# Schedule of the half-batch one-hot lookups of the eleventh small table in a DLRM tower kernel

A Trainium2 kernel in raw Bass, reviewed for correctness before it was run.

## The reference

~~~python
import numpy as np
import jax
import jax.numpy as jnp
def _softmax(x, axis=-1):
    return jax.nn.softmax(x, axis=axis)
def _gelu(x):
    return jax.nn.gelu(x, approximate=True)
def _silu(x):
    return jax.nn.silu(x)
def _sigmoid(x):
    return jax.nn.sigmoid(x)
def _layernorm(x, axis=-1, eps=1e-05):
    m = jnp.mean(x, axis=axis, keepdims=True)
    v = jnp.var(x, axis=axis, keepdims=True)
    return (x - m) / jnp.sqrt(v + eps)
def _scatter_add(tgt, idx, src, axis=0):
    return tgt.at[idx].add(src)
def _segment_sum(src, seg, n):
    return jax.ops.segment_sum(src, seg, n)
kernel_name = 'mk_dlrm_tower_d1_rec_r8_455df3'
def setup_inputs(seed: int=0):
    np.random.seed(seed)
    _w = jnp.asarray
    def _rec_inputs():
        import jax
        import jax.numpy as jnp
        _tk = jax.random.key(seed)
        dense_ctx = jax.random.normal(jax.random.fold_in(_tk, 190), (2048, 16), jnp.float32)
        ids = jnp.stack([jax.random.randint(jax.random.fold_in(_tk, 200 + f), (2048,), 0, v, jnp.int32) for f, v in enumerate([1000, 1250, 125000, 1250, 1250, 1000, 12500, 12500, 1000, 1250, 1250, 12500, 1000, 1250, 1000, 1000, 1250, 1000, 1250, 12500, 1250, 1000, 12500, 12500, 12500, 12500, 1250])], axis=1)
        tbl_0 = 0.05 * jax.random.normal(jax.random.fold_in(_tk, 500 + 0), (1000, 128), jnp.float32)
        tbl_1 = 0.05 * jax.random.normal(jax.random.fold_in(_tk, 500 + 1), (1250, 128), jnp.float32)
        tbl_2 = 0.05 * jax.random.normal(jax.random.fold_in(_tk, 500 + 2), (125000, 128), jnp.float32)
        tbl_3 = 0.05 * jax.random.normal(jax.random.fold_in(_tk, 500 + 3), (1250, 128), jnp.float32)
        tbl_4 = 0.05 * jax.random.normal(jax.random.fold_in(_tk, 500 + 4), (1250, 128), jnp.float32)
        tbl_5 = 0.05 * jax.random.normal(jax.random.fold_in(_tk, 500 + 5), (1000, 128), jnp.float32)
        tbl_6 = 0.05 * jax.random.normal(jax.random.fold_in(_tk, 500 + 6), (12500, 128), jnp.float32)
        tbl_7 = 0.05 * jax.random.normal(jax.random.fold_in(_tk, 500 + 7), (12500, 128), jnp.float32)
        tbl_8 = 0.05 * jax.random.normal(jax.random.fold_in(_tk, 500 + 8), (1000, 128), jnp.float32)
        tbl_9 = 0.05 * jax.random.normal(jax.random.fold_in(_tk, 500 + 9), (1250, 128), jnp.float32)
        tbl_10 = 0.05 * jax.random.normal(jax.random.fold_in(_tk, 500 + 10), (1250, 128), jnp.float32)
        tbl_11 = 0.05 * jax.random.normal(jax.random.fold_in(_tk, 500 + 11), (12500, 128), jnp.float32)
        tbl_12 = 0.05 * jax.random.normal(jax.random.fold_in(_tk, 500 + 12), (1000, 128), jnp.float32)
        tbl_13 = 0.05 * jax.random.normal(jax.random.fold_in(_tk, 500 + 13), (1250, 128), jnp.float32)
        tbl_14 = 0.05 * jax.random.normal(jax.random.fold_in(_tk, 500 + 14), (1000, 128), jnp.float32)
        tbl_15 = 0.05 * jax.random.normal(jax.random.fold_in(_tk, 500 + 15), (1000, 128), jnp.float32)
        tbl_16 = 0.05 * jax.random.normal(jax.random.fold_in(_tk, 500 + 16), (1250, 128), jnp.float32)
        tbl_17 = 0.05 * jax.random.normal(jax.random.fold_in(_tk, 500 + 17), (1000, 128), jnp.float32)
        tbl_18 = 0.05 * jax.random.normal(jax.random.fold_in(_tk, 500 + 18), (1250, 128), jnp.float32)
        tbl_19 = 0.05 * jax.random.normal(jax.random.fold_in(_tk, 500 + 19), (12500, 128), jnp.float32)
        tbl_20 = 0.05 * jax.random.normal(jax.random.fold_in(_tk, 500 + 20), (1250, 128), jnp.float32)
        tbl_21 = 0.05 * jax.random.normal(jax.random.fold_in(_tk, 500 + 21), (1000, 128), jnp.float32)
        tbl_22 = 0.05 * jax.random.normal(jax.random.fold_in(_tk, 500 + 22), (12500, 128), jnp.float32)
        tbl_23 = 0.05 * jax.random.normal(jax.random.fold_in(_tk, 500 + 23), (12500, 128), jnp.float32)
        tbl_24 = 0.05 * jax.random.normal(jax.random.fold_in(_tk, 500 + 24), (12500, 128), jnp.float32)
        tbl_25 = 0.05 * jax.random.normal(jax.random.fold_in(_tk, 500 + 25), (12500, 128), jnp.float32)
        tbl_26 = 0.05 * jax.random.normal(jax.random.fold_in(_tk, 500 + 26), (1250, 128), jnp.float32)
        _rk = jax.random.fold_in(_tk, 7)
        W_top1 = 0.0521996 * jax.random.normal(jax.random.fold_in(_tk, 801), (367, 512), jnp.float32)
        W_top2 = 0.0441942 * jax.random.normal(jax.random.fold_in(_tk, 802), (512, 256), jnp.float32)
        W_top3 = 0.0625 * jax.random.normal(jax.random.fold_in(_tk, 803), (256, 1), jnp.float32)
        b_top1 = jnp.zeros((512,), jnp.float32)
        b_top2 = jnp.zeros((256,), jnp.float32)
        return (dense_ctx, ids, tbl_0, tbl_1, tbl_2, tbl_3, tbl_4, tbl_5, tbl_6, tbl_7, tbl_8, tbl_9, tbl_10, tbl_11, tbl_12, tbl_13, tbl_14, tbl_15, tbl_16, tbl_17, tbl_18, tbl_19, tbl_20, tbl_21, tbl_22, tbl_23, tbl_24, tbl_25, tbl_26, W_top1, b_top1, W_top2, b_top2, W_top3)
    dense_ctx, ids, tbl_0, tbl_1, tbl_2, tbl_3, tbl_4, tbl_5, tbl_6, tbl_7, tbl_8, tbl_9, tbl_10, tbl_11, tbl_12, tbl_13, tbl_14, tbl_15, tbl_16, tbl_17, tbl_18, tbl_19, tbl_20, tbl_21, tbl_22, tbl_23, tbl_24, tbl_25, tbl_26, W_top1, b_top1, W_top2, b_top2, W_top3 = _rec_inputs()
    def _L0_rec_setup():
        import jax, jax.numpy as jnp
        import numpy as np
        def _tri_indices(num_feas):
            return np.array([i * num_feas + j for j in range(1, num_feas) for i in range(j)], dtype=np.int32)
        key = jax.random.key(seed)
        batch, num_feas, embed_dim = (2048, 27, 128)
        inputs = jax.random.normal(key, (batch, num_feas, embed_dim), dtype=jnp.float32)
        return {'inputs': inputs, 'num_feas': num_feas}
    _L0_rec_all = _L0_rec_setup()
    _L0_rec_in = {k: v for k, v in _L0_rec_all.items() if k in ()}
    del _L0_rec_all
    return {'dense_ctx': dense_ctx, 'ids': ids, 'tbl_0': tbl_0, 'tbl_1': tbl_1, 'tbl_2': tbl_2, 'tbl_3': tbl_3, 'tbl_4': tbl_4, 'tbl_5': tbl_5, 'tbl_6': tbl_6, 'tbl_7': tbl_7, 'tbl_8': tbl_8, 'tbl_9': tbl_9, 'tbl_10': tbl_10, 'tbl_11': tbl_11, 'tbl_12': tbl_12, 'tbl_13': tbl_13, 'tbl_14': tbl_14, 'tbl_15': tbl_15, 'tbl_16': tbl_16, 'tbl_17': tbl_17, 'tbl_18': tbl_18, 'tbl_19': tbl_19, 'tbl_20': tbl_20, 'tbl_21': tbl_21, 'tbl_22': tbl_22, 'tbl_23': tbl_23, 'tbl_24': tbl_24, 'tbl_25': tbl_25, 'tbl_26': tbl_26, 'W_top1': W_top1, 'b_top1': b_top1, 'W_top2': W_top2, 'b_top2': b_top2, 'W_top3': W_top3}
def reference(dense_ctx, ids, tbl_0, tbl_1, tbl_2, tbl_3, tbl_4, tbl_5, tbl_6, tbl_7, tbl_8, tbl_9, tbl_10, tbl_11, tbl_12, tbl_13, tbl_14, tbl_15, tbl_16, tbl_17, tbl_18, tbl_19, tbl_20, tbl_21, tbl_22, tbl_23, tbl_24, tbl_25, tbl_26, W_top1, b_top1, W_top2, b_top2, W_top3):
    import jax
    import jax.numpy as jnp
    def _L0_rec_ref(inputs, num_feas):
        import jax, jax.numpy as jnp
        import numpy as np
        def _tri_indices(num_feas):
            return np.array([i * num_feas + j for j in range(1, num_feas) for i in range(j)], dtype=np.int32)
        dot = jnp.einsum('bnd,bmd->bnm', inputs, inputs)
        idx = jnp.asarray(_tri_indices(num_feas))
        flat = dot.reshape(inputs.shape[0], num_feas * num_feas)
        return flat[:, idx]
    e = jnp.stack([tbl_0[ids[:, 0]], tbl_1[ids[:, 1]], tbl_2[ids[:, 2]], tbl_3[ids[:, 3]], tbl_4[ids[:, 4]], tbl_5[ids[:, 5]], tbl_6[ids[:, 6]], tbl_7[ids[:, 7]], tbl_8[ids[:, 8]], tbl_9[ids[:, 9]], tbl_10[ids[:, 10]], tbl_11[ids[:, 11]], tbl_12[ids[:, 12]], tbl_13[ids[:, 13]], tbl_14[ids[:, 14]], tbl_15[ids[:, 15]], tbl_16[ids[:, 16]], tbl_17[ids[:, 17]], tbl_18[ids[:, 18]], tbl_19[ids[:, 19]], tbl_20[ids[:, 20]], tbl_21[ids[:, 21]], tbl_22[ids[:, 22]], tbl_23[ids[:, 23]], tbl_24[ids[:, 24]], tbl_25[ids[:, 25]], tbl_26[ids[:, 26]]], axis=1)
    z = _L0_rec_ref(e, 27)
    z = z.reshape(z.shape[0], -1)
    h = jnp.concatenate([z, dense_ctx], axis=1)
    h = jnp.maximum(h @ W_top1 + b_top1, 0.0)
    h = jnp.maximum(h @ W_top2 + b_top2, 0.0)
    y = h @ W_top3
    return y
_drawn_inputs = setup_inputs
def setup_inputs(seed=0):
    import zlib
    import numpy as np
    out = dict(_drawn_inputs(seed))
    spreads = {'b_top1': (0.0, 0.1), 'b_top2': (0.0, 0.1)}
    factors = {}
    for name, (base, spread) in spreads.items():
        noise = np.random.default_rng([zlib.crc32(name.encode()), seed]).standard_normal(out[name].shape)
        drawn = base * np.exp(spread * noise) if base else spread * noise
        out[name] = jnp.asarray(drawn.astype(out[name].dtype))
    for name, factor in factors.items():
        out[name] = (out[name] * factor).astype(out[name].dtype)
    return out
~~~

## The kernel before

This version passed the check below.

~~~python
import concourse.bass as bass
from concourse import mybir
from contextlib import ExitStack
P = 128
BATCH = 2048
NF = 27
ST = 4
NS = BATCH // (ST * P)
TABLE_ROWS = [1000, 1250, 125000, 1250, 1250, 1000, 12500, 12500, 1000, 1250, 1250, 12500, 1000, 1250, 1000, 1000,
              1250, 1000, 1250, 12500, 1250, 1000, 12500, 12500, 12500, 12500, 1250]
HOT = [f for f in range(NF) if TABLE_ROWS[f] == 1000] + [26, 20]
HALF = 18
COLD = [f for f in range(NF) if f not in HOT and f != HALF] + [HALF]
SLOTS = COLD + HOT
NH, NC = len(HOT), len(COLD)
TABLES = HOT + [HALF]
NT = len(TABLES)
CR = 125
CHUNKS = [TABLE_ROWS[f] // CR for f in TABLES]
FROM = [sum(CHUNKS[:h]) for h in range(NT + 1)]
NCH = FROM[NH]
NX = CHUNKS[NH]
CH = max(CHUNKS)
KINDS = sorted(set(CHUNKS))
CR0 = 112
NDIST = (NF - 1) // 2
JC = 9
KC = NF // JC
KP = JC * NDIST
ND = 16
D0 = P - KP
D1 = ND - D0
KROWS = [P, KP + D1 + 1, KP]
H1, H2 = 512, 256
M1, M2 = H1 // P, H2 // P
SC = P // 2
WN = 2 * NF
SG = 32
BS = 8
NB_DOT = SG // BS
RP = NF - 1
SR = NF * RP + 1 + NDIST
TG = 4
NG = -(-NC // TG)
BACK = 3
NGX = (NC - 1) // TG
NR = 3
NI = 4
NO = 4
HALVES = [(0, 0), (0, 1)]
NB = 4
PLACE = [h % NB for h in range(NH)] + [3]
BEFORE = [max([g for g in range(h) if PLACE[g] == PLACE[h]], default=-1) for h in range(NT)]
LAG1 = 2
LAG2 = 3
STORED = 16 * (4 + 2)
FIRST_CHUNK, HALF_STEPS, TILE_STEPS, FIRST_TILE, BANK_STEPS, GATHER_STEPS = 1.3, 5, 23, 12, 2, 3
FIRST_LOOKUP, FIRST_GATHER, LANDING, LEAD = 15, 9, 5, 24
assert ST == 4 and LAG1 < LAG2 < ST and NCH % NO == 0 and NH % 2 == 0 and NX == 10 and NGX == BACK + 1 == NG - 1
def gathers(n, t):
    return NC - 1 if (n, t // 2) in HALVES else NC
def within_reach():
    begun, landed = {}, []
    step = FIRST_GATHER
    for k in range(NS * ST):
        for f in range(gathers(k // ST, k % ST)):
            begun.setdefault((k, f // TG), step)
            step += GATHER_STEPS
        landed.append(step + LANDING)
    chunks, banks = [], []
    step = FIRST_LOOKUP
    for n in range(NS):
        for c in range(NCH):
            step += 1 if n else FIRST_CHUNK
            chunks.append(step)
        for t in range(ST):
            if t % 2 == 0 and (n, t // 2) in HALVES:
                step += HALF_STEPS
            step = max(step, landed[ST * n + t]) + (FIRST_TILE if n == 0 and t < 2 else TILE_STEPS)
            banks += [step - BANK_STEPS * (NB_DOT - 1 - b) for b in range(NB_DOT)]
    return {at: [sum(done <= begin - LEAD for done in of) for of in (chunks, banks)] for at, begin in begun.items()}
def pair_rows():
    rows = []
    for j in range(NF):
        for d in range(1, NDIST + 1):
            if j + d < NF:
                of = j, j + d
            elif j < NF - 1:
                of = j + 1, j + d - RP
            else:
                of = 0, NDIST + d
            a, b = SLOTS[of[0]], SLOTS[of[1]]
            hi, lo = max(a, b), min(a, b)
            rows.append(hi * (hi - 1) // 2 + lo)
    return rows
def dlrm_tower(nc, x):
    fp32, f32r, i32 = mybir.dt.float32, mybir.dt.float32r, mybir.dt.int32
    ALU = mybir.AluOpType
    ACT = mybir.ActivationFunctionType
    with ExitStack() as ctx:
        def sb(name, shape, dt=fp32):
            return ctx.enter_context(nc.sbuf_tensor(name, shape, dt))
        def ps(name, shape):
            return ctx.enter_context(nc.psum_tensor(name, shape, fp32))
        def sem(name):
            return ctx.enter_context(nc.semaphore(name))
        eT = sb("eT", [P, 2, P // 2, NF + NH, 2])
        table_hi = sb("table_hi", [CR, FROM[NT], P], f32r)
        table_lo = sb("table_lo", [CR, FROM[NT], P], f32r)
        rows = [sb(f"rows{i}", [P, NC, P]) for i in range(NR)]
        hot_ids = [sb(f"hot_ids{i}", [P, ST * P], i32) for i in range(NI)]
        half_ids = sb("half_ids", [P, ST * P], i32)
        onehot = sb("onehot", [CR, NO, ST * P], f32r)
        row_number = sb("row_number", [P, len(KINDS), CH])
        cold_ids = sb("cold_ids", [P, NS * ST, NC], i32)
        ident = sb("ident", [P, P])
        dots = [sb(f"dots{i}", [P, WN, SG]) for i in range(2)]
        zT = [sb(f"zT{i}", [P, KC, P]) for i in range(2)]
        w1 = sb("w1", [P, KC, H1])
        w2 = sb("w2", [P, M1, H2])
        w3 = sb("w3", [P, M2])
        b2 = sb("b2", [P, M2])
        h1 = sb("h1", [P, M1, P])
        h2 = sb("h2", [P, M2, P])
        results = sb("results", [1, 2, P])
        y = [results[:, i, :] for i in range(2)]
        places = [dots[0][0:CR, :, :].rearrange("p i g -> p (i g)"), dots[1][0:CR, :, :].rearrange("p i g -> p (i g)"),
                  w2[0:CR, :, :].rearrange("p c n -> p (c n)"), w1[0:CR, :, :].rearrange("p c n -> p (c n)")]
        staging = [places[PLACE[h]][:, 0:CHUNKS[h] * P].rearrange("p (c d) -> p c d", d=P) for h in range(NT)]
        scratch = [nc.dram_tensor(f"dots_scratch{i}", (SR, P), fp32, kind="Internal").ap() for i in range(2)]
        ps_hot = [ps(f"ps_hot{i}", [P, ST * P]) for i in range(2)]
        ps_tr_h1 = ps("ps_tr_h1", [P, 3, 4, P])
        ps_dot_h2 = ps("ps_dot_h2", [P, 3, 4, P])
        apart = [bank.rearrange("p a c d -> p (a c) d")[0:CR] for bank in (ps_tr_h1, ps_dot_h2)]
        ps_tr = [ps_tr_h1[:, i] for i in range(2)]
        ps_dot = [ps_dot_h2[:, i].rearrange("p c d -> p (c d)") for i in range(2)]
        ps_h1 = ps_tr_h1[:, 2]
        ps_h2 = ps_dot_h2[:, 2]
        last_h1 = [ps_hot[0][:, 0:P], ps_hot[1][:, 0:P], ps_tr[0][:, 0, :], ps_tr[1][:, 0, :]]
        last_h2 = [ps_dot[0][:, 0:P], ps_h1[:, 0, :]]
        banks = [ps_hot[0], ps_hot[1], ps_dot[0], ps_dot[1]]
        cold_ids_ready = [sem(f"cold_ids_ready{part}") for part in range(2)]
        hot_ids_ready = [sem(f"hot_ids_ready{i}") for i in range(NI)]
        raw_ready = [sem(f"raw_ready{h}") for h in range(NT)]
        first_ready = [sem(f"first_ready{part}") for part in range(2)]
        w1_ready = sem("w1_ready")
        w2_ready = sem("w2_ready")
        w3_ready = sem("w3_ready")
        b2_ready = sem("b2_ready")
        dense_ready = [sem(f"dense_ready{i}") for i in range(2)]
        row_number_ready = sem("row_number_ready")
        ident_zero = sem("ident_zero")
        ident_ready = sem("ident_ready")
        cleared = sem("cleared")
        hi_ready = sem("hi_ready")
        hi_kept = sem("hi_kept")
        lo_ready = sem("lo_ready")
        onehot_ready = sem("onehot_ready")
        onehot_used = sem("onehot_used")
        half_ids_ready = sem("half_ids_ready")
        half_onehot_ready = sem("half_onehot_ready")
        half_onehot_used = sem("half_onehot_used")
        half_read = sem("half_read")
        hot_read = [sem(f"hot_read{i}") for i in range(2)]
        rows_ready = [[sem(f"rows_ready{t}_{part}") for part in range(2)] for t in range(ST)]
        transposed = [sem(f"transposed{t}") for t in range(ST)]
        tr_read = [sem(f"tr_read{i}") for i in range(2)]
        dot_done = sem("dot_done")
        dot_read = [sem(f"dot_read{i}") for i in range(2)]
        dots_stored = [sem(f"dots_stored{i}") for i in range(2)]
        z_ready = [sem(f"z_ready{i}") for i in range(2)]
        l1_done = sem("l1_done")
        h1_ready = sem("h1_ready")
        l2_done = sem("l2_done")
        h2_ready = sem("h2_ready")
        l3_done = sem("l3_done")
        l1_part_done = sem("l1_part_done")
        h1_part_ready = [sem(f"h1_part_ready{i}") for i in range(2)]
        l2_part_done = sem("l2_part_done")
        h2_part_ready = sem("h2_part_ready")
        y_ready = sem("y_ready")
        y_stored = [sem(f"y_stored{i}") for i in range(2)]
        z_last = [sem(f"z_last{c}") for c in range(KC)]
        sync_waited = sem("sync_waited")
        block = ctx.enter_context(nc.Block())
        def tile(n, t):
            return ST * n + t
        def uses(n, t):
            return (ST // 2) * n + t // 2
        def column0(t):
            return NH * (t // 2)
        def bank_reads(n, t, k):
            return 2 * tile(n, t) + k // 2
        def copy_products(copy, i, k):
            of = banks[k][0:SC + WN, 0:BS * WN].rearrange("p (g w) -> p w g", w=WN)
            return copy(dots[i][0:SC + WN, :, BS * k:BS * k + BS], of)
        def looked_up(n, c):
            return (n, c) in HALVES
        def halves_before(n, c):
            return sum(half < (n, c) for half in HALVES)
        def landed(n, t, part):
            return 16 * sum(gathers(m, t) - TG * BACK if part else TG * BACK for m in range(n + 1))
        def groups(n, t):
            return -(-gathers(n, t) // TG)
        def groups_through(n, t, g):
            return sum(groups(m, t) for m in range(n)) + g + 1
        def groups_before(n, t, g):
            return sum(groups(k // ST, k % ST) for k in range(tile(n, t))) + g
        def tr_pair(n, t, g):
            return groups_before(n, t, g) % 2
        def bank_uses(n, t, g):
            return groups_before(n, t, g) // 2
        def banks_through(n, t, pair):
            return (groups_before(n, t, groups(n, t)) + 1 - pair) // 2
        def hot_uses(n, h):
            return (NH // 2) * n + h // 2
        def ids_uses(n, h):
            return len(range(h % NI, NH, NI)) * n + h // NI
        def chunks(h):
            return range(FROM[h], FROM[h + 1])
        def parts(h):
            return 2 if h == 0 else 1
        def part_of(h, part):
            size = CHUNKS[h] // parts(h)
            return size * part, size * (part + 1)
        def splits(h, part=1):
            return part + 1 if h == 0 else h + 2
        def in_table(table, h, part):
            a, b = part_of(h, part)
            return table[:, FROM[h] + a:FROM[h] + b]
        def halves(n, c):
            return NX * halves_before(n, c)
        def behind(n, t, lag):
            return (n, t - lag) if t >= lag else (n - 1, ST + t - lag)
        LAST = [(NS - 1, t) for t in range(ST)]
        def group(n, t, g):
            return range(TG * g, min(TG * g + TG, gathers(n, t)))
        def load_table(engine, h, part=0):
            a, b = part_of(h, part)
            of = x["hot"][h].rearrange("(p c) d -> p c d", p=CR)
            for at in (slice(0, CR0), slice(CR0, CR)):
                engine.dma_start(staging[h][at, a:b], of[at, a:b])\
                      .then_inc(raw_ready[h] if h else first_ready[part], 16)
        def store_dots(engine, i, groups):
            for s in groups:
                c, b = s // 2, s % 2
                at = SC * c + b
                to = scratch[i][1:1 + NF * RP, SG * s:SG * s + SG].rearrange("(j i) g -> j i g", i=RP)
                engine.dma_start(to, dots[i][at:at + WN - 1:2, NF * b + 1:NF * b + NF, :]).then_inc(dots_stored[i], 16)
        def store_first(engine, i, b):
            to = scratch[i][1 + NF * RP:SR, :].rearrange("i (c b g) -> c b i g", b=2, g=SG)[:, b]
            engine.dma_start(to, dots[i][b:b + SC + 1:SC, NF * b + NF - NDIST:NF * b + NF, :])\
                  .then_inc(dots_stored[i], 16)
        def load_pairs(engine, i, c, signal):
            pairs = bass.AP(scratch[i].tensor, (JC * c * (RP + 1) + 1) * P, [[(RP + 1) * P, JC], [P, NDIST], [1, P]])
            engine.dma_start(zT[i][0:KP, c, :], pairs).then_inc(signal, 16)
        @block.sync
        def _(sp):
            def wait(signal, count):
                sp.wait_ge(signal, count)
                sp.sem_inc(sync_waited, 1)
            def load_hot_ids(n, h):
                ids = x["hot_ids"][h:h + 1, bass.ds(n * (ST * P), ST * P)].rearrange("a s -> (a s)")
                sp.dma_start(hot_ids[h % NI][:, :], ids.partition_broadcast(P))\
                  .then_inc(hot_ids_ready[h % NI], 16)
            def load_half_ids(n):
                ids = x["hot_ids"][NH:NH + 1, bass.ds(n * (ST * P), ST * P)].rearrange("a s -> (a s)")
                sp.dma_start(half_ids[:, :], ids.partition_broadcast(P)).then_inc(half_ids_ready, 16)
            def load_weights():
                sp.wait_ge(lo_ready, splits(NH))
                sp.wait_ge(hi_kept, NH)
                at = 0
                for c in range(KC):
                    k = KROWS[c] - (c == 1)
                    sp.dma_start(w1[0:k, c, :], x["w1"][at:at + k, :]).then_inc(w1_ready, 16)
                    at += k
                bias_row = w1[KROWS[1] - 1:KROWS[1], 1, :]
                sp.dma_start(bias_row, x["b1"].rearrange("(a n) -> a n", a=1)).then_inc(w1_ready, 16)
                with nc.allow_non_contiguous_dma(reason="256 weights onto the partitions, once"):
                    sp.dma_start(w3[:, :], x["w3"].rearrange("(m p) o -> p (m o)", p=P)).then_inc(w3_ready, 16)
                    sp.dma_start(b2[:, :], x["b2"].rearrange("(m p) -> p m", p=P)).then_inc(b2_ready, 16)
                sp.dma_start(w2[:, :, :], x["w2"].rearrange("(c p) n -> p c n", p=P)).then_inc(w2_ready, 16)
                sp.wait_ge(cleared, 2)
            def supertile(n, first=False, final=False):
                for h in range(NI, NH):
                    if first:
                        sp.wait_ge(lo_ready, splits(BEFORE[h]))
                        if BEFORE[h]:
                            sp.wait_ge(hi_kept, BEFORE[h])
                        load_table(sp, h)
                    wait(onehot_ready, NCH * n + FROM[h - NI + 1])
                    load_hot_ids(n, h)
                if first:
                    load_half_ids(0)
                    sp.dma_start(cold_ids[:, ST:, :], x["cold_ids"][:, ST:, :]).then_inc(cold_ids_ready[1], 16)
                    sp.wait_ge(lo_ready, splits(BEFORE[NH]))
                    sp.wait_ge(hi_kept, BEFORE[NH])
                    load_table(sp, NH)
                    load_weights()
                if not final:
                    wait(onehot_ready, NCH * (n + 1))
                for t in range(ST):
                    i = t % 2
                    end = final and t == ST - 1
                    samples = bass.ds(tile(n, t) * P, P)
                    wait(z_ready[i], 16 * KC * uses(n, t))
                    wait(dot_read[0], 2 * tile(n, t) + 2)
                    wait(dot_read[1], 2 * tile(n, t) + 2)
                    store_dots(sp, i, range(2) if end else range(4))
                    for b in range(1 if end else 2):
                        store_first(sp, i, b)
                    if not (first and t == 0):
                        wait(l1_done, tile(n, t) - 1)
                    sp.dma_start(zT[i][KP:P, 0, :], x["dense"][0:D0, samples]).then_inc(dense_ready[i], 16)
                    sp.dma_start(zT[i][KP:KP + D1, 1, :], x["dense"][D0:ND, samples]).then_inc(dense_ready[i], 16)
                    if not final:
                        load_hot_ids(n + 1, t)
                    if t == 2 and (looked_up(n + 1, 0) or looked_up(n + 1, 1)):
                        wait(half_onehot_ready, halves(n, 2))
                        load_half_ids(n + 1)
                    wait(dots_stored[i], STORED * (uses(n, t) + 1))
                    for c in range(KC):
                        if not end:
                            load_pairs(sp, i, c, z_ready[i])
                        elif c != 1:
                            load_pairs(sp, i, c, z_last[c])
            sp.dma_start(cold_ids[:, 0:ST, :], x["cold_ids"][:, 0:ST, :]).then_inc(cold_ids_ready[0], 16)
            load_hot_ids(0, 0)
            load_table(sp, 0, 1)
            load_hot_ids(0, 1)
            sp.wait_ge(first_ready[1], 32)
            load_table(sp, 2)
            load_hot_ids(0, 2)
            sp.wait_ge(raw_ready[1], 32)
            load_hot_ids(0, 3)
            supertile(0, first=True)
            for n in range(1, NS - 1):
                supertile(n)
            supertile(NS - 1, final=True)
            for i in range(2):
                sp.wait_ge(y_stored[i], 16 * (ST // 2) * NS)
                sp.wait_ge(dots_stored[i], STORED * (ST // 2) * NS)
        @block.gpsimd
        def _(pool):
            pool.iota(row_number[:, 0, :], pattern=[[1, CH]], base=0, channel_multiplier=KINDS[0],
                      allow_small_or_imprecise_dtypes=True).then_inc(row_number_ready, 1)
            pool.iota(row_number[:, 1, :], pattern=[[1, CH]], base=0, channel_multiplier=KINDS[1],
                      allow_small_or_imprecise_dtypes=True).then_inc(row_number_ready, 1)
            pool.memset(ident[:, :], 0.0).then_inc(ident_zero, 1)
            pool.wait_ge(ident_zero, 1)
            pool.affine_select(out=ident[:, :], in_=ident[:, :], compare_op=ALU.not_equal, fill=1.0, base=0,
                               pattern=[[-1, P]], channel_multiplier=1).then_inc(ident_ready, 1)
            reach = within_reach()
            chunks_done = banks_done = 0
            for k in range(NS * ST):
                n, t = k // ST, k % ST
                if k in (0, ST):
                    pool.wait_ge(cold_ids_ready[k // ST], 16)
                n0, t0 = (k - NR) // ST, (k - NR) % ST
                for f in range(gathers(n, t)):
                    g = f // TG
                    if f % TG == 0 and n0 >= 0 and g < groups(n0, t0):
                        pool.wait_ge(transposed[t0], groups_through(n0, t0, g))
                    if f % TG == 0 and reach[k, g][0] > chunks_done:
                        chunks_done = reach[k, g][0]
                        pool.wait_ge(onehot_used, chunks_done)
                    if f % TG == 0 and reach[k, g][1] > banks_done:
                        banks_done = reach[k, g][1]
                        pool.wait_ge(dot_done, banks_done)
                    pool.indirect_dma_start(
                        out=rows[k % NR][:, f, :], out_offset=None, in_=x["cold"][f][:, :],
                        in_offset=bass.IndirectOffsetOnAxis(ap=cold_ids[:, k, f:f + 1], axis=0),
                    ).then_inc(rows_ready[t][g // BACK], 16)
        @block.vector
        def _(dve):
            def split_low(h, part=0):
                a, b = part_of(h, part)
                dve.wait_ge(hi_ready, splits(h, part))
                high = apart[h % 2][:, 0:CHUNKS[h]] if h else in_table(table_hi, h, part)
                dve.tensor_tensor(in_table(table_lo, h, part), staging[h][:, a:b], high,
                                  ALU.subtract).then_inc(lo_ready, 1)
            def half_onehots(n, c, pairs):
                dve.wait_ge(half_ids_ready, 16 * len({m for m, _ in HALVES if m <= n}))
                for j in pairs:
                    if j < NO and (c == 0 or not looked_up(n, 0)):
                        dve.wait_ge(onehot_used, NCH * n + NCH - NO + j + 1)
                    elif j >= NO:
                        dve.wait_ge(half_onehot_used, halves(n, c) + 2 * (j - NO + 1))
                    elif j == 0:
                        dve.wait_ge(half_onehot_used, halves(n, c))
                    for b in range(2):
                        k = 2 * j + b
                        row = row_number[0:CR, KINDS.index(CHUNKS[NH]), k:k + 1]
                        dve.tensor_scalar(onehot[:, j % NO, 2 * P * b:2 * P * b + 2 * P],
                                          half_ids[0:CR, 2 * P * c:2 * P * c + 2 * P], row, None, ALU.is_equal)\
                           .then_inc(half_onehot_ready, 1)
            def supertile(n, first=False, final=False):
                if not first:
                    dve.wait_ge(half_onehot_used, halves(n, 0))
                for h in range(NH):
                    if first:
                        split_low(h)
                    dve.wait_ge(hot_ids_ready[h % NI], 16 * (ids_uses(n, h) + 1))
                    for c in chunks(h):
                        if first and h == 0 and c == part_of(0, 1)[0]:
                            split_low(0, 1)
                        if not (first and c < NO):
                            dve.wait_ge(onehot_used, NCH * n + c - NO + 1)
                        k = c - FROM[h]
                        row = row_number[0:CR, KINDS.index(CHUNKS[h]), k:k + 1]
                        dve.tensor_scalar(onehot[:, c % NO, :], hot_ids[h % NI][0:CR, :], row, None,
                                          ALU.is_equal).then_inc(onehot_ready, 1)
                if first:
                    split_low(NH)
                if looked_up(n, 0):
                    half_onehots(n, 0, range(NX // 2))
                for t in range(ST):
                    i = t % 2
                    for g in range(groups(n, t)):
                        if tr_pair(n, t, g) == 1:
                            f = group(n, t, g)
                            dve.wait_ge(transposed[t], groups_through(n, t, g))
                            if not (first and t == 0):
                                dve.wait_ge(dot_done, NB_DOT * (tile(n, t) - 1))
                            at = column0(t) + f[0]
                            dve.tensor_copy(eT[:, i, :, at:at + len(f), :],
                                            ps_tr[1][:, 0:len(f), :].rearrange("d f (q b) -> d q f b", b=2))\
                               .then_inc(tr_read[1], 1)
                    if looked_up(n, 1) and t == 1:
                        half_onehots(n, 1, range(NO))
                    dve.wait_ge(dots_stored[i], STORED * uses(n, t))
                    for k in (0, 2):
                        dve.wait_ge(dot_done, NB_DOT * tile(n, t) + k + 1)
                        copy_products(dve.tensor_copy, i, k).then_inc(dot_read[0], 1)
                    if looked_up(n, 1) and t == 1:
                        half_onehots(n, 1, range(NO, NX // 2))
            for i in range(2):
                dve.memset(zT[i][96:P, 1, :], 1.0).then_inc(cleared, 1)
            dve.wait_ge(row_number_ready, 2)
            supertile(0, first=True)
            for n in range(1, NS - 1):
                supertile(n)
            supertile(NS - 1, final=True)
            for m in range(2, M1):
                dve.wait_ge(l1_part_done, m + 1)
                dve.tensor_scalar(h1[:, m, :], last_h1[m], 0.0, None, ALU.max).then_inc(h1_part_ready[1], 1)
        @block.scalar
        def _(act):
            def split_high(h, part=0):
                a, b = part_of(h, part)
                act.wait_ge(raw_ready[h] if h else first_ready[part], 32)
                if h > 2:
                    act.wait_ge(lo_ready, splits(h - 2))
                if h:
                    act.copy(apart[h % 2][:, 0:CHUNKS[h]].bitcast(f32r), staging[h]).then_inc(hi_ready, 1)
                    act.copy(in_table(table_hi, h, part), staging[h][:, a:b]).then_inc(hi_kept, 1)
                else:
                    act.copy(in_table(table_hi, h, part), staging[h][:, a:b]).then_inc(hi_ready, 1)
            def half_out(n, c):
                act.wait_ge(half_onehot_used, halves(n, c) + NX)
                if c:
                    act.wait_ge(dot_done, NB_DOT * (tile(n, 1) + 1))
                at = column0(2 * c) + NC - 1
                act.copy(eT[:, :, :, at, :], ps_hot[0][:, 0:2 * P].rearrange("d (i q b) -> d i q b", i=2, b=2))\
                   .then_inc(half_read, 1)
            def hidden1(n, t):
                act.wait_ge(l1_done, tile(n, t) + 1)
                act.activation(h1[:, :, :], ps_h1[:, :, :], ACT.Relu).then_inc(h1_ready, 1)
            def hidden2(n, t):
                act.wait_ge(l2_done, tile(n, t) + 1)
                for m in range(M2):
                    act.activation(h2[:, m, :], ps_h2[:, m, :], ACT.Relu, bias=b2[:, m:m + 1]).then_inc(h2_ready, 1)
            def output(n, t, ending=False):
                act.wait_ge(l3_done, tile(n, t) + 1)
                if ending:
                    act.wait_ge(y_stored[t % 2], 16 * uses(n, t))
                elif not (isinstance(n, int) and tile(n, t) == 0):
                    before = behind(n, t, 1)
                    act.wait_ge(y_stored[before[1] % 2], 16 * (uses(*before) + 1))
                act.copy(y[t % 2], ps_h2[0:1, M2, :]).then_inc(y_ready, 1)
            def store_y(n, t):
                act.wait_ge(y_ready, tile(n, t) + 1)
                act.dma_start(x["y"][bass.ds(tile(n, t) * P, P), :].rearrange("s o -> o s"), y[t % 2])\
                   .then_inc(y_stored[t % 2], 16)
            def products_out(n, t):
                i = t % 2
                act.wait_ge(dots_stored[i], STORED * uses(n, t))
                for k in (1, 3):
                    act.wait_ge(dot_done, NB_DOT * tile(n, t) + k + 1)
                    copy_products(act.copy, i, k).then_inc(dot_read[1], 1)
            def transposed_out(n, t, g, first):
                f = group(n, t, g)
                act.wait_ge(transposed[t], groups_through(n, t, g))
                if not (first and t == 0):
                    act.wait_ge(dot_done, NB_DOT * (tile(n, t) - 1))
                at = column0(t) + f[0]
                act.copy(eT[:, t % 2, :, at:at + len(f), :],
                         ps_tr[0][:, 0:len(f), :].rearrange("d f (q b) -> d q f b", b=2)).then_inc(tr_read[0], 1)
            def supertile(n, first=False, final=False):
                if not first:
                    act.wait_ge(dot_done, NB_DOT * ST * n)
                for h in range(NH):
                    act.wait_ge(onehot_used, NCH * n + FROM[h + 1])
                    act.copy(eT[:, :, :, NC + h:NC + h + NH + 1:NH, :],
                             ps_hot[h % 2][:, :].rearrange("d (a i q b) -> d i q a b", a=2, i=2, b=2))\
                       .then_inc(hot_read[h % 2], 1)
                    if first and h + NB < NH:
                        split_high(h + NB)
                    if first and h == BEFORE[NH]:
                        split_high(NH)
                if looked_up(n, 0):
                    half_out(n, 0)
                for t in range(ST):
                    end = final and t == ST - 1
                    own = [g for g in range(groups(n, t)) if tr_pair(n, t, g) == 0]
                    for g in own:
                        if not (end and g >= BACK):
                            transposed_out(n, t, g, first)
                    if first and t == LAG2:
                        act.wait_ge(b2_ready, 16)
                    if not (first and t < LAG2):
                        hidden2(*behind(n, t, LAG2))
                    if not (first and t < LAG1):
                        hidden1(*behind(n, t, LAG1))
                    for g in own:
                        if end and g >= BACK:
                            transposed_out(n, t, g, first)
                    if not (first and t < LAG2):
                        output(*behind(n, t, LAG2))
                    products_out(n, t)
                    if looked_up(n, 1) and t == 1:
                        half_out(n, 1)
                    if not (first and t < LAG2):
                        store_y(*behind(n, t, LAG2))
            load_table(act, 0, 0)
            load_table(act, 1)
            split_high(0, 0)
            split_high(0, 1)
            load_table(act, 3)
            for h in range(1, NB):
                split_high(h)
            supertile(0, first=True)
            for n in range(1, NS - 1):
                supertile(n)
            supertile(NS - 1, final=True)
            act.wait_ge(dot_read[0], 2 * ST * NS)
            act.wait_ge(dot_read[1], 2 * ST * NS)
            act.wait_ge(z_ready[1], 16 * KC * uses(*LAST[ST - 1]))
            store_dots(act, 1, range(2, 4))
            store_first(act, 1, 1)
            hidden2(*LAST[1])
            hidden1(*LAST[2])
            output(*LAST[1])
            store_y(*LAST[1])
            act.wait_ge(dots_stored[1], STORED * (uses(*LAST[3]) + 1))
            load_pairs(act, 1, 1, z_last[1])
            hidden2(*LAST[2])
            output(*LAST[2], ending=True)
            store_y(*LAST[2])
            for m in range(2):
                act.wait_ge(l1_part_done, m + 1)
                act.activation(h1[:, m, :], last_h1[m], ACT.Relu).then_inc(h1_part_ready[0], 1)
            for m in range(M2):
                act.wait_ge(l2_part_done, m + 1)
                act.activation(h2[:, m, :], last_h2[m], ACT.Relu, bias=b2[:, m:m + 1]).then_inc(h2_part_ready, 1)
            output(*LAST[3], ending=True)
            store_y(*LAST[3])
        @block.tensor
        def _(pe):
            def lookups(n, first):
                for h in range(NH):
                    if first:
                        pe.wait_ge(lo_ready, splits(h, 0))
                        if h:
                            pe.wait_ge(hi_kept, h)
                    pe.wait_ge(hot_read[h % 2], hot_uses(n, h))
                    if h < 2 and not first:
                        pe.wait_ge(dot_read[h], bank_reads(n, 0, h) - 1)
                    for c in chunks(h):
                        if first and h == 0 and c == part_of(0, 1)[0]:
                            pe.wait_ge(lo_ready, splits(0, 1))
                        pe.wait_ge(onehot_ready, NCH * n + c + 1)
                        pe.matmul(ps_hot[h % 2][:, :], table_hi[:, c, :], onehot[:, c % NO, :],
                                  start=(c == FROM[h]), stop=False)
                        pe.matmul(ps_hot[h % 2][:, :], table_lo[:, c, :], onehot[:, c % NO, :],
                                  start=False, stop=(c == FROM[h + 1] - 1)).then_inc(onehot_used, 1)
            def half_lookup(n, c, first):
                if c == 0:
                    pe.wait_ge(hot_read[0], hot_uses(n, NH))
                    if first:
                        pe.wait_ge(lo_ready, splits(NH))
                        pe.wait_ge(hi_kept, NH)
                else:
                    pe.wait_ge(dot_read[0], 2 * tile(n, 1) + 1)
                for k in range(NX):
                    j, b = k // 2, k % 2
                    pe.wait_ge(half_onehot_ready, halves(n, c) + k + 1)
                    of = onehot[:, j % NO, 2 * P * b:2 * P * b + 2 * P]
                    pe.matmul(ps_hot[0][:, 0:2 * P], table_hi[:, FROM[NH] + k, :], of, start=(k == 0), stop=False)
                    pe.matmul(ps_hot[0][:, 0:2 * P], table_lo[:, FROM[NH] + k, :], of, start=False, stop=(k == NX - 1))\
                      .then_inc(half_onehot_used, 1)
            def transposes(n, t, g):
                if g in (0, BACK):
                    part = g // BACK
                    pe.wait_ge(rows_ready[t][part], landed(n, t, part))
                pair = tr_pair(n, t, g)
                pe.wait_ge(tr_read[pair], bank_uses(n, t, g))
                for f in group(n, t, g):
                    last = pe.transpose(ps_tr[pair][:, f - TG * g, :], rows[tile(n, t) % NR][:, f, :], ident[:, :])
                last.then_inc(transposed[t], 1)
            def products(n, t, q, first):
                if q == 0:
                    for pair in range(2):
                        pe.wait_ge(tr_read[pair], banks_through(n, t, pair))
                        pe.wait_ge(hot_read[pair], hot_uses(n + 1, pair))
                    if looked_up(n, t // 2):
                        pe.wait_ge(half_read, halves_before(n, t // 2) + 1)
                for k in (2 * q, 2 * q + 1):
                    if not (first and t == 0):
                        pe.wait_ge(dot_read[k % 2], bank_reads(n, t, k) - 1)
                    for g in range(BS):
                        for c in range(2):
                            e = eT[:, t % 2, SG * c + BS * k + g, column0(t):column0(t) + NF, :]
                            last = pe.matmul(banks[k][SC * c:SC * c + WN, WN * g:WN * g + WN],
                                             e.rearrange("d a b -> d (a b)"), e.rearrange("d a b -> d b a"),
                                             start=True, stop=True)
                    last.then_inc(dot_done, 1)
            def layer1(n, t, m):
                i = t % 2
                if m == 0:
                    pe.wait_ge(dense_ready[i], 32 * (uses(n, t) + 1))
                    pe.wait_ge(z_ready[i], 16 * KC * (uses(n, t) + 1))
                    pe.wait_ge(h1_ready, tile(n, t))
                for c in range(KC):
                    k = KROWS[c]
                    last = pe.matmul(ps_h1[:, m, :], w1[0:k, c, m * P:(m + 1) * P], zT[i][0:k, c, :],
                                     start=(c == 0), stop=(c == KC - 1))
                if m == M1 - 1:
                    last.then_inc(l1_done, 1)
            def last_layer1():
                pe.wait_ge(dense_ready[1], 32 * (uses(*LAST[3]) + 1))
                for c in range(KC):
                    pe.wait_ge(z_last[c], 16)
                    k = KROWS[c]
                    for m in range(M1):
                        of = pe.matmul(last_h1[m], w1[0:k, c, m * P:(m + 1) * P], zT[1][0:k, c, :],
                                       start=(c == 0), stop=(c == KC - 1))
                        if c == KC - 1:
                            of.then_inc(l1_part_done, 1)
            def layer2(n, t):
                pe.wait_ge(h1_ready, tile(n, t) + 1)
                pe.wait_ge(y_ready, tile(n, t))
                for m in range(M2):
                    for c in range(M1):
                        last = pe.matmul(ps_h2[:, m, :], w2[:, c, m * P:(m + 1) * P], h1[:, c, :],
                                         start=(c == 0), stop=(c == M1 - 1))
                last.then_inc(l2_done, 1)
            def last_layer2():
                for m in range(M2):
                    for at, c in enumerate((0, 2, 1, 3)):
                        if m == 0:
                            pe.wait_ge(h1_part_ready[c // 2], c % 2 + 1)
                        of = pe.matmul(last_h2[m], w2[:, c, m * P:(m + 1) * P], h1[:, c, :],
                                       start=(at == 0), stop=(at == M1 - 1))
                    of.then_inc(l2_part_done, 1)
            def layer3(n, t, parts=False):
                if not parts:
                    pe.wait_ge(h2_ready, M2 * (tile(n, t) + 1))
                else:
                    pe.wait_ge(y_ready, tile(n, t))
                for m in range(M2):
                    if parts:
                        pe.wait_ge(h2_part_ready, m + 1)
                    last = pe.matmul(ps_h2[0:1, M2, :], w3[:, m:m + 1], h2[:, m, :],
                                     start=(m == 0), stop=(m == M2 - 1))
                last.then_inc(l3_done, 1)
            def supertile(n, first=False, final=False):
                lookups(n, first)
                if looked_up(n, 0):
                    half_lookup(n, 0, first)
                for t in range(ST):
                    end = final and t == ST - 1
                    for g in range(groups(n, t)):
                        if end and g == BACK:
                            for m in range(BACK - 1, M1):
                                layer1(*behind(n, t, LAG1), m)
                            layer2(*behind(n, t, LAG2))
                        elif g and not (first and t <= LAG1 or end and g > BACK):
                            layer1(*behind(n, t, LAG1), g - 1)
                        transposes(n, t, g)
                    if looked_up(n, t // 2) and not (first and t <= LAG1 or end):
                        layer1(*behind(n, t, LAG1), M1 - 1)
                    if not (first and t < LAG2 or end):
                        layer2(*behind(n, t, LAG2))
                    if end:
                        layer3(*behind(n, t, LAG2))
                    products(n, t, 0, first)
                    if first and t == LAG1:
                        pe.wait_ge(w1_ready, 16 * (KC + 1))
                        pe.wait_ge(w2_ready, 16)
                        pe.wait_ge(w3_ready, 16)
                        for m in range(M1):
                            layer1(n, 0, m)
                    if not (first and t < LAG2 or end):
                        layer3(*behind(n, t, LAG2))
                    products(n, t, 1, first)
                    if looked_up(n, 1) and t == 1:
                        half_lookup(n, 1, first)
            pe.wait_ge(ident_ready, 1)
            supertile(0, first=True)
            for n in range(1, NS - 1):
                supertile(n)
            supertile(NS - 1, final=True)
            layer2(*LAST[1])
            for m in range(M1):
                layer1(*LAST[2], m)
            layer3(*LAST[1])
            layer2(*LAST[2])
            layer3(*LAST[2])
            last_layer1()
            last_layer2()
            layer3(*LAST[3], parts=True)
def kernel(**inputs):
    import numpy as np
    import concourse.bacc as bacc
    from concourse.bass_utils import run_bass_kernel_spmd
    nc = bacc.Bacc("TRN2", target_bir_lowering=False, num_devices=1)
    ids = np.asarray(inputs["ids"]).reshape(NS * ST, 2, 2, SG, NF).transpose(0, 1, 3, 2, 4).reshape(BATCH, NF)
    w1 = np.ascontiguousarray(inputs["W_top1"])
    npairs = NF * NDIST
    order = pair_rows()
    w1_rows = (order[0:KP] + list(range(npairs, npairs + D0)) + order[KP:2 * KP]
               + list(range(npairs + D0, npairs + ND)) + order[2 * KP:])
    arrays = {
        "cold_ids": np.ascontiguousarray(ids[:, COLD].reshape(NS * ST, P, NC).transpose(1, 0, 2)),
        "hot_ids": np.ascontiguousarray(ids[:, TABLES].T),
        "dense": np.ascontiguousarray(np.asarray(inputs["dense_ctx"]).T),
        "w1": np.ascontiguousarray(w1[w1_rows]),
        "b1": np.ascontiguousarray(inputs["b_top1"]),
        "w2": np.ascontiguousarray(inputs["W_top2"]),
        "b2": np.ascontiguousarray(inputs["b_top2"]),
        "w3": np.ascontiguousarray(inputs["W_top3"]),
    }
    for f in range(NF):
        arrays[f"tbl_{f}"] = np.ascontiguousarray(inputs[f"tbl_{f}"])
    x = {name: nc.dram_tensor(f"in_{name}", a.shape, mybir.dt.from_np(a.dtype), kind="ExternalInput").ap()
         for name, a in arrays.items()}
    x["cold"] = [x[f"tbl_{f}"] for f in COLD]
    x["hot"] = [x[f"tbl_{f}"] for f in TABLES]
    x["y"] = nc.dram_tensor("out_y", (BATCH, 1), mybir.dt.float32, kind="ExternalOutput").ap()
    dlrm_tower(nc, x)
    r = run_bass_kernel_spmd(nc, [{f"in_{name}": a for name, a in arrays.items()}], core_ids=[0])
    return r.results[0]["out_y"]
~~~

## The change

The tower gathers cold embedding rows by indirect DMA and looks ten small tables up on TensorE through one-hot matmuls. Feature 18 is gathered for most tiles and looked up only for the half supertiles listed in `HALVES`. The change moves the two looked-up halves from both halves of supertile 0 to the second half of supertile 0 and the second half of the last supertile. This spreads the relief of the gather queue over the run and leaves the first tiles free of the extra lookup.

~~~diff
--- before.py
+++ after.py
@@ -46,9 +46,9 @@
 NGX = (NC - 1) // TG
 NR = 3
 NI = 4
 NO = 4
-HALVES = [(0, 0), (0, 1)]
+HALVES = [(0, 1), (3, 1)]
 NB = 4
 PLACE = [h % NB for h in range(NH)] + [3]
 BEFORE = [max([g for g in range(h) if PLACE[g] == PLACE[h]], default=-1) for h in range(NT)]
 LAG1 = 2
~~~

## The check

The check is the build for the chip, then a run in the instruction-level simulator with its race detector on. The run must end, and the outputs must be finite and agree with the reference within bounds. The ways it can end:

A. it passes
B. a data race: two accesses to the same memory (SBUF, PSUM or DRAM) that nothing orders, a PSUM bank conflict among them
C. a semaphore race: a wait that different increments can meet, or an increment or clear that is not ordered with a wait and can change what the wait sees
D. deadlock or hang: instructions wait on each other for ever, whether the build finds the cycle, the simulator stops, or the run times out
E. NaN or inf turns up in an output or on the way
F. wrong values: finite, but they differ from the reference by more than the check allows
G. a read of memory that was never written or still holds another tile's data, or an access out of bounds
H. the build refuses the kernel: no space, an operand or instruction that the hardware rules do not allow, or a check of the builder such as low-precision accumulation
I. the chip stops the program with an error

## The review, before the run

Constants: NH=10, NC=17, NCH=84, NX=10, NS=4. `gathers` is now 16 for (0,2), (0,3), (3,2) and (3,3), and 17 elsewhere. Group counts per tile are 5,5,4,4 / 5×4 / 5×4 / 5,5,4,4.

**Checked and found safe**
- `half_ids`: loaded for n=0, then for n=3 during n=2, t=2 after `wait(half_onehot_ready, halves(n, 2))` = 10. DVE waits for 16, then 32.
- `half_onehot_ready`: PE waits for 1..10 for (0,1) and 11..20 for (3,1), which matches the increments.
- One-hot slots: with c=1 and no c=0, pairs 0..3 wait for `onehot_used` 81..84 (plus 252 for n=3). Pair 4 waits for `half_onehot_used` 2 or 12. Main lookups of n=1 wait for 10.
- `ps_hot[0]` for the half: PE waits for `dot_read[0]` ≥ 2·tile(n,1)+1. `products` at t=2 waits for `half_read` 1 or 2.
- eT column 26 (hot 9 for t<2, the half for t≥2): `half_out` waits for `dot_done` 8 or 56.
- `rows` column 16: tile 6 skips its g=4 wait because tile 3 has four groups. Its g=3 wait on `transposed[3]` already follows tile 0's transposes in PE order.
- Last tile: `groups_before(3,3,0)` = 72, so ACT owns groups 0 and 2 and DVE owns 1 and 3. layer1 still gets m=0..3, and no wait cycle appears.
- `within_reach` counts only work that its model finishes before each gather, so it adds no cycle.
- `table_hi`/`table_lo` of the half at (0,1): the c≠0 branch of `half_lookup` has no table wait. ACT's copies for h=8 and 9 follow `split_high(NH)`, and `products` waits for them through `hot_read`. DVE's half one-hots follow `split_low(NH)`. In-order engines cover this.

**Least trusted place: PSUM behind the half table's split**

`split_high(NH)` has h=10, so it writes `apart[0]`, which is `ps_tr_h1`. Ten chunks of 128 fp32 cover banks 0, 1 and half of bank 2. `split_low(NH)` on DVE reads the same bytes. Banks 0 and 1 are also `ps_tr[0]` and `ps_tr[1]`, the targets of PE's transposes.

Before the change, `half_lookup(0, 0, first=True)` ran between `lookups` and the first `transposes`. It waited on `pe.wait_ge(lo_ready, splits(NH))` = 12 and `hi_kept` = 10. That wait protected the tables and also kept the transposes off `apart[0]`. Both waits sit under `if c == 0`. With (0,0) gone from `HALVES`, that branch is never reached.

What PE has waited for at `transposes(0, 0, 0)`:
- `lo_ready` ≥ splits(9) = 11, one short of the half's 12.
- `hi_kept` ≥ 9, while the half is the 10th.
- `hot_read[1]` ≥ 4, which is ACT's h=7 copy; ACT issues `split_high(NH)` after it.
- `onehot_ready` ≥ 84, whose last increment comes just before DVE's `split_low(NH)`.
- `rows_ready[0][0]` = 192, from the gathers only.
- `tr_read[0]` ≥ 0, which is no wait.

None of these follows ACT's write or DVE's read of `apart[0]`. In the kernel's own step model tile 0's rows land near step 65 and the lookups end near 124, so the rows do not delay PE. DVE's subtract streams 1280 PSUM elements, well over 1 µs, just as PE finishes its last four chunks. PE's write to bank 0 is therefore unordered with DVE's read, and probably close in time. The Trainium skill's PSUM page says a TensorE write and a VectorE read of one bank and quadrant must be kept apart by a semaphore. If the write lands first, `table_lo` for the half is also wrong, but a race detector should report before any value is compared.

Chances: A 6%, B 86%, C 2%, D 2%, E 0.5%, F 2%, G 0.5%, H 0.5%, I 0.5%.

Forecast: B

## The result

The version failed with a data race.

~~~text
PsumBankConflict: PSUM bank conflict (core 0): PE WRITE(ps_tr_h1) and the earlier Activation WRITE(ps_tr_h1) both use PSUM bank 2, partitions 0-31, and nothing orders them: the earlier instruction is Activation instruction #35 and engine PE is only synchronized with Activation instructions through #34. Two engines may not access one 2048-byte PSUM bank within the same 32-partition quadrant at the same time, reads included and whether or not their bytes overlap (here partitions 0-124 on Activation and 0-127 on PE): the bank is one single-ported RAM per partition and the hardware does not arbitrate. On trn2 the NEFF runs to completion and NRT reports TRAINIUM_NC_ERROR_TYPE_PSUM_COLLISION (NRT_EXEC_COMPLETED_WITH_ERR, code 1004), a colliding read can return corrupted data and a colliding Activation or DVE write is mostly dropped; measured for every pairing of a PE write, an Activation read or write and a DVE read or write in one block, clean across quadrants and across banks. Order the two with a semaphore wait, or put them on different banks. (neuron-cc's scheduler fences such pairs, in a pass concourse does not run; Tile serializes the accesses to each PSUM bank.)
Prior Instruction I-2504 : ACT TensorCopy wait:S[lo_ready]>=10 out=[dt.float32r@ps_tr_h1_set:[[1536, 125], [1, 1280]]] in=[dt.float32@w1_set:[[1536, 125], [1, 1280]]]  update:S[hi_ready]++1
Current Instruction I-3228 :  PE Matmult wait:S[tr_read0]>=0 out=[dt.float32@ps_tr_h1_set:[[1536, 128], [1, 128]]] in=[dt.float32@ident_set:[[128, 128], [1, 128]], dt.float32@rows0_set:[[2176, 128], [1, 128]]] start_tensor_calc=True stop_tensor_calc=True is_transpose=True tile_size=(128, 128) tile_position=(0, 0) 
~~~

## Why

**The fault.** `split_high(NH)` and `split_low(NH)` use `apart[0]`, which is `ps_tr_h1`, as scratch when they split the half table. The first transposes write the same tensor through `ps_tr[0]`. The waits on PE that kept the two apart sat in the call `half_lookup(0, 0, first)`. Two of them, under `if c == 0`, name the split itself:

`pe.wait_ge(lo_ready, splits(NH))`
`pe.wait_ge(hi_kept, NH)`

These also needed `first`, so they ran only for the half (0, 0). That call's waits on `hot_read[0]` (count 5, ACT's h = 8 copy) and `half_onehot_ready` are met by later ACT and DVE instructions, so they ordered the accesses too. The new line `HALVES = [(0, 1), (3, 1)]` drops (0, 0). `if looked_up(n, 0): half_lookup(n, 0, first)` is then never true and both waits vanish. The split itself still runs, because `if first and h == BEFORE[NH]: split_high(NH)` does not depend on `HALVES`.

**Reading the message.** The prior instruction waits for `lo_ready` >= 10. In `split_high` that count is `splits(h - 2)`, so h - 2 = 8 and h = 10 = NH. It writes 1280 elements per partition, which is ten chunks of 128. The current instruction is a transpose of `rows0` that waits for `tr_read0` >= 0. Only pair 0 with `groups_before` = 0 gives that count, so it is the first group of tile (0, 0). `ps_hot` takes one bank each for its two tensors, so chip bank 2 fits the first bank of `ps_tr_h1`.

The number #35 can be counted as well. Count ACT's DMAs and copies from one, leaving out separate waits:

- The preamble has 14.
- Loop trips h = 0 to 5 have three each, which makes 32.
- h = 6 is #33, and the `eT` copy of h = 7 is #34.
- BEFORE[NH] = 7, so the next copy, `split_high(NH)` into PSUM, is #35.

PE's newest knowledge of ACT is `pe.wait_ge(hot_read[h % 2], hot_uses(n, h))` at h = 9. That count is 4 on `hot_read[1]`, reached by h = 7, which is #34. PE's other waits stop short too: `lo_ready` at 11 where the half makes 12, and `hi_kept` at 9 where the half makes 10. The gathers' `rows_ready` carries nothing about ACT. `products` does wait for later `hot_read` counts, but the transposes come before it.

By the code, DVE's subtract in `split_low(NH)`, which reads the same scratch, is unordered with the transposes as well. The tool stopped at the ACT write and does not report that pair.

**Repair.** None is shown. The smallest one is to make the wait unconditional in the first supertile, between `lookups(n, first)` and the first transpose (not run):

`if first: pe.wait_ge(lo_ready, splits(NH))`

A count of 12 means that DVE has read `apart[0]`. DVE's read itself waited for `hi_ready` 12, so ACT's write is behind it. This orders the real accesses and does more than silence the checker. Moving `pe.wait_ge(hi_kept, NH)` along with it keeps the original table guard explicit. The earlier version waited on both at this point and passed, so the waits themselves should add no cycle. Putting (0, 0) back into `HALVES` would also restore the guard, but it gives the first tiles back the extra lookup that the change took away.

The second new entry, (3, 1), has no part in this conflict.

**Not settled.** The run ended at the first conflict. It does not show whether the rest of the new schedule is clean, nor whether the two accesses would overlap in time.

## On a chip

It could do harm. The Trainium skill's PSUM page says that a TensorE write at the same time as a ScalarE or VectorE access to one bank and quadrant raises a collision error, with a colliding ScalarE or VectorE write mostly dropped and colliding reads mostly wrong. By the code, a transpose that lands between ACT's write and DVE's subtract would also corrupt `table_lo` for the half table; whether the timing on a chip brings either about is not shown.

## The review in hindsight

The review was right in letter and cause. The deciding step was to see that "Both waits sit under `if c == 0`" and that "That wait protected the tables and also kept the transposes off `apart[0]`". It then listed the waits PE has passed at `transposes(0, 0, 0)`, leaving out only `ident_ready` and the older `hot_read[0]` count, and compared them with what the half's split needs. Its line on `hot_read[1]`, "ACT issues `split_high(NH)` after it", is the same boundary that the tool prints as #34 against #35.

It expected the closest clash to be PE's write against DVE's read, while the tool named ACT's earlier write. The review had listed both accesses as unordered, so this is a difference in which pair is reported first and not a flaw in the argument.

## What to carry to other kernels

When a schedule table or flag decides whether a block runs, list the waits inside that block and ask what else they order besides the block's own data. Here a wait for a table also fenced PSUM that was shared with unrelated transposes, and it disappeared with its caller while the work it fenced still ran. For scratch laid over a PSUM bank, put the fence next to the bank's next user, and compare the semaphore counts that this user has really waited for with each engine's last access to the scratch.
